# A change to a kernel

A Trainium2 kernel in raw Bass. Each change is traced through the code before it is run; then its result is given, and at the end why.

## The inputs

From the reference program:

~~~python
kernel_name = 'mk_decoder_postln_d1_seqx_r4_370b8a'
~~~

The reference program's inputs, by name, type and shape:

~~~text
x: float32 [2, 512, 1024]
ctx_4096: float32 [2, 1024, 1024]
L0_attn_w_q: float32 [1024, 4096]
L0_attn_w_k: float32 [1024, 1024]
L0_attn_w_v: float32 [1024, 1024]
L0_attn_w_o: float32 [4096, 1024]
L0_attn_w_lq: float32 [1024, 256]
L0_attn_w_lk: float32 [256, 4096]
L0_attn_w_lv: float32 [1024, 4096]
L0_attn_w_lo: float32 [4096, 1024]
L0_xattn_x1_scale: float32 [1]
L0_xattn_x1_zp: float32 [1]
L0_xattn_x2_scale: float32 [1]
L0_xattn_x2_zp: float32 [1]
L0_ffn_weight: float32 [1024, 1024]
~~~

## The kernel

This version passes the check below. Parts that the changes do not touch are left out, as marked.

~~~python
from contextlib import ExitStack
import numpy as np
import concourse.bass as bass
from concourse import mybir
ALU = mybir.AluOpType
ACT = mybir.ActivationFunctionType
F32 = mybir.dt.float32
F32R = mybir.dt.float32r
BF16 = mybir.dt.bfloat16
RMAX = bass.bass_isa.ReduceOp.max
P = 128
B, S, D = 2, 512, 1024
H, KVH, HD = 32, 8, 128
# ... lines 14 to 17 left out
KT = D // P
TT = S // P
N = 512
# ... lines 21 to 26 left out
FP8_MAX, ABS_EPS = 448.0, 1e-12
C_LK, C_KV, C_Q, C_LV, C_PREV, C_OWN, CHUNKS = 0, 2, 6, 14, 22, 30, 38
C_LQ = 4
C_TAIL = 8
PER_BATCH = C_LQ + KVH * CHUNKS + C_TAIL
RAW, SPLIT = 4, 6
AHEAD = 4
RAW_SLOT = [c % 4 if c < 32 else (c - 32) % 3 for c in range(CHUNKS)]
# ... lines 35 to 42 stand in the diff
PT = [(0, 0, 0, 512), (1, 1, 512, 384), (3, 1, 896, 128), (2, 2, 1024, 256)]
SPW = 1280
PT_BANKS = [(0, 0, 512), (1, 512, 512), (2, 1024, 256)]
def positions():
    one = [LQ_POS + c for c in range(C_LQ)] + list(range(CHUNKS)) * KVH + [TAIL_POS + c for c in range(C_TAIL)]
    return one * B
# ... lines 49 to 66 left out
def program(nc, wstream, xt, x, ctxt, wf, cos, sin, mask, ident, quant, out):
    ctx = ExitStack()
    with ctx:
        def sem(name):
            return ctx.enter_context(nc.semaphore(name))
        r_dram = nc.dram_tensor("r_scratch", (2, P, TT, N), F32, kind="Internal").ap()
        q2_dram = nc.dram_tensor("q2_scratch", (2 * B * KT, P, N), BF16, kind="Internal").ap()
        wf_hi_dram, wf_lo_dram = (nc.dram_tensor(n, (2 * KT, P, N), F32, kind="Internal").ap()
                                  for n in ("wf_hi_scratch", "wf_lo_scratch"))
        NT = B * TT
        def sb(name, shape, dt, stack=ctx):
            return stack.enter_context(nc.sbuf_tensor(name, shape, dt))
        cos_sb, sin_sb, mask_sb = (sb(n, [P, S], F32) for n in ("cos_sb", "sin_sb", "mask_sb"))
        ident_sb = sb("ident_sb", [P, P], F32)
        ones, ident_b = sb("ones", [P, P], F32), sb("ident_b", [P, P], BF16)
        row_min, row_sum, row_inv = (sb(n, [P, 2, TT], F32) for n in ("row_min", "row_sum", "row_inv"))
        stats = sb("stats", [P, NT, 2, 6], F32)
        moments = sb("moments", [P, NT, 2], F32)
        spread, shift = sb("spread", [P, NT], F32), sb("shift", [P, NT], F32)
        row_abs = sb("row_abs", [P, NT], F32)
        qv = sb("qv", [P, 4], F32)
        sc = sb("sc", [P, 28], F32)
        q1_sums, q1_shift = sb("q1_sums", [P, NT], F32), sb("q1_shift", [P, NT], F32)
# ... lines 90 to 96 stand in the diff
            k_hi, k_lo = (sb(n, [P, S], F32R, mem) for n in ("k_hi", "k_lo"))
            v_hi, v_lo = (sb(n, [P, TT, HD], F32R, mem) for n in ("v_hi", "v_lo"))
            q_hi, q_lo = (sb(n, [P, HG, S], F32R, mem) for n in ("q_hi", "q_lo"))
            lk_hi, lk_lo = (sb(n, [P, HG, S], F32R, mem) for n in ("lk_hi", "lk_lo"))
            lv_hi, lv_lo = (sb(n, [P, TT, HG * HD], F32R, mem) for n in ("lv_hi", "lv_lo"))
            probs = sb("probs", [P, 2, SPW], F32, mem)
            pT_hi, pT_lo = (sb(n, [P, SPW], F32R, mem) for n in ("pT_hi", "pT_lo"))
            acc = sb("acc", [P, TT, D], F32, mem)
            o_hi, o_lo = (sb(n, [P, UNITS, S], F32R, mem) for n in ("o_hi", "o_lo"))
            w_raw = sb("w_raw", [P, RAW, N], F32, mem)
            w_hi, w_lo = (sb(n, [P, SPLIT, N], F32R, mem) for n in ("w_hi", "w_lo"))
            q1T = sb("q1T", [P, TT, D], BF16, mem)
        def at(kb, name, shape, dt):
            with ExitStack() as mem:
                if kb:
                    sb(f"ahead_of_{name}", [P, 256 * kb], F32, mem)
                return sb(name, shape, dt, mem)
        corr0 = at(106, "corr0", [P, D], F32)
        q1_0, q1f_0 = at(132, "q1_0", [P, TT, D], BF16), at(148, "q1f_0", [P, 2, D], F32)
        q2_0 = at(140, "q2_0a", [P, KT, N], BF16), at(156, "q2_0b", [P, KT, N], BF16)
# ... lines 117 to 120 left out
        parked_0, parked = at(112, "parked_0", [P, D], F32), at(80, "parked", [P, TT - 1, D], F32)
# ... lines 122 to 130 left out
        XS, WS, INV, C1, C2, C3, EPS_AT, W_PART, W_RUN, W_ALL, X_PART, X_ALL, NRZ1 = range(12, 25)
        def col(c):
            return sc[:, c:c + 1]
# ... lines 134 to 138 left out
        BANK_A = [ctx.enter_context(nc.psum_tensor(f"bank_a{i}", [P, N], F32)) for i in range(4)]
        BANK_B = [ctx.enter_context(nc.psum_tensor(f"bank_b{i}", [P, N], F32)) for i in range(4)]
# ... lines 141 to 168 left out
        pT_hi_done, pT_lo_done = sem("pT_hi_done"), sem("pT_lo_done")
        o_ready, o_hi_done, o_lo_done = sem("o_ready"), sem("o_hi_done"), sem("o_lo_done")
        part_ready = sem("part_ready")
        added = sem("added")
# ... lines 173 to 175 left out
        stage_in = sem("stage_in")
        affine = sem("affine")
        piece_clipped = sem("piece_clipped")
# ... lines 179 to 184 stand in the diff
        wf_out, wf_hi_in, wf_lo_in = sem("wf_out"), sem("wf_hi_in"), sem("wf_lo_in")
        cols_added = sem("cols_added")
# ... lines 187 to 207 left out
        def wait(eng, s, value):
            if not isinstance(value, int) or value > 0:
                eng.wait_ge(s, value)
# ... lines 211 to 219 left out
        def _(sp):
            def load(b, g, c, pos, n):
                slot = RAW_SLOT[pos]
                if RAW_BACK[n]:
                    sp.wait_ge(lo_done, chunk(b, g, c) - RAW_BACK[n] + 1)
                row = chunk(0, g, c)
                sp.dma_start(w_raw[:, slot], wstream[row]).then_inc(raw_in[slot], 16)
            def store_split(m):
# ... lines 228 to 260 stand in the diff
            sp.dma_start(qv[:], quant).then_inc(qv_in, 16)
            for quarter in range(4):
                load_x(sp, 0, quarter)
                load(0, 0, quarter - C_LQ, LQ_POS + quarter, chunk(0, 0, quarter - C_LQ))
            for b in range(B):
                last = KVH - 1 if b == B - 1 else KVH
                for c in range(CHUNKS):
                    load(b, 0, c, c, chunk(b, 0, c))
                    if b == 0 and c == 1:
                        for table, src in ((cos_sb, cos), (sin_sb, sin), (ident_sb, ident), (mask_sb, mask)):
                            sp.dma_start(table[:], src).then_inc(consts_in, 16)
                    if b == 0 and c == 16:
                        sp.dma_start(acc[:].rearrange("p t n -> p (t n)"), x[0]).then_inc(acc_in, 16)
                    pieces(b, 0, c)
                with sp.Fori(1, last) as g:
# ... lines 276 to 278 left out
                if b + 1 < B:
                    for c in range(C_TAIL):
                        load(b, KVH, c, TAIL_POS + c, chunk(b, KVH, c))
                    for c in range(C_LQ):
                        load(b + 1, 0, c - C_LQ, LQ_POS + c, chunk(b + 1, 0, c - C_LQ))
            b = B - 1
            for c in range(CHUNKS):
                load(b, KVH - 1, c, c, chunk(b, 1, c))
                pieces(b, KVH - 1, c)
                if c == C_OWN:
                    sp.wait_ge(chunk_used, chunk(b, KVH - 1, C_PREV))
                    sp.wait_ge(wf_out, 32 * (2 * KT - 2))
                    for k in range(KT - 1):
                        load_split(wf_hi, wf_hi_dram, k, wf_hi_in)
            for c in range(C_TAIL // 2):
                load(b, KVH, c, TAIL_POS + c, chunk(b, KVH, c))
            store_split(2 * KT - 1)
            sp.wait_ge(scores_ready, 4 * UNITS * KVH * B)
            for h in range(2):
                sp.dma_start(xs[:, :, N * h:N * (h + 1)], r_dram[h]).then_inc(xs_in, 16)
            sp.wait_ge(wf_out, 32 * 2 * KT)
            load_split(wf_hi, wf_hi_dram, KT - 1, wf_hi_in)
            for c in range(C_TAIL // 2, C_TAIL):
                load(b, KVH, c, TAIL_POS + c, chunk(b, KVH, c))
                for k in (2 * c - C_TAIL, 2 * c - C_TAIL + 1):
                    load_split(wf_lo, wf_lo_dram, k, wf_lo_in)
            sp.wait_ge(chunk_used, B * PER_BATCH)
            sp.wait_ge(q2_out, 16 * 2 * KVH * B)
            for n in range(KT // 2):
                sp.dma_start(q2[:, 2 * n:2 * n + 2].rearrange("p a (h n) -> p (a h) n", h=2),
                             q2_dram[2 * KT * b + 4 * n:2 * KT * b + 4 * n + 4].rearrange("h p n -> p h n")
                             ).then_inc(q2_in, 16)
            for i in range(NT):
                sp.wait_ge(y_done, i + 1)
                sp.dma_start(out[i // TT, i % TT], tile(i)).then_inc(y_out, 16)
            sp.wait_ge(y_out, 16 * NT)
        @block.gpsimd
        def _(pool):
# ... lines 317 to 321 left out
            def add_columns(b, G, j):
                pool.wait_ge(q2_done, 2 * G + j + 1)
                pool.wait_ge(cols_added, 2 * G + j + b + 1)
# ... lines 325 to 331 stand in the diff
                pool.wait_ge(corr_done, 2 * (i // TT) + 2)
                nc.gpsimd.tensor_tensor(acc[:, i % TT], acc[:, i % TT], corr[:], ALU.add).then_inc(corr_added, 1)
            def group(b, g, first):
                G = g + KVH * b
                for c in range(CHUNKS):
                    low(b, g, c, c)
                    if c == 12 and first:
                        wait(pool, colsum_ready, 2 * b)
                        nc.gpsimd.memset(col_part[:], 0.0).then_inc(cols_added, 1)
                    if c in (16, 28):
# ... lines 342 to 349 stand in the diff
                group(b, 0, True)
                with pool.Fori(1, KVH) as g:
                    group(b, g, False)
                for c in range(C_TAIL):
                    low(b, KVH, c, TAIL_POS + c)
# ... lines 355 to 362 left out
        def _(act):
            def high(b, g, c, pos, n):
# ... lines 365 to 369 left out
                nc.scalar.activation(w_hi[:, s], w_raw[:, r], ACT.Copy).then_inc(hi_done, 1)
            def high_ahead(b, g, c, table_g):
                c += AHEAD
                over = CHUNKS if table_g < KVH else C_TAIL
                if c < over:
                    high(b, g, c, c, (table_g, chunk(b, table_g, c)))
                elif table_g < KVH:
                    high(b, g + 1, c - CHUNKS, c - CHUNKS, (table_g + 1, chunk(b, table_g + 1, c - CHUNKS)))
                elif b + 1 < B:
                    c -= C_TAIL + C_LQ
                    high(b + 1, 0, c, LQ_POS + C_LQ + c, (0, chunk(b + 1, 0, c)))
            def split_x(b, quarter):
                if b:
# ... lines 383 to 387 left out
                    elif quarter < 3:
                        load_x(act, b, quarter + 1)
                act.wait_ge(x_in[quarter % 2], 16 * (2 * b + quarter // 2 + 1))
                nc.scalar.activation(xT_hi[:, 2 * quarter:2 * quarter + 2].rearrange("p k n -> p (k n)"),
                                     x_raw[quarter % 2], ACT.Copy).then_inc(x_hi_done, 1)
            def rotated_high(G, i, hi):
                act.wait_ge(rope_sum, ROPES * G + i + 1)
                nc.scalar.activation(hi, rope_a[i % 2], ACT.Copy).then_inc(rope_hi, 1)
# ... lines 396 to 401 left out
            def pT_high(G, u):
                for i, (bank, at, w) in enumerate(PT_BANKS):
                    act.wait_ge(pT_ready, 3 * (UNITS * G + u) + i + 1)
                    nc.scalar.activation(pT_hi[:, at:at + w], BANK_B[bank][:, 0:w], ACT.Copy).then_inc(pT_hi_done, 1)
            def o_high(G, u):
                act.wait_ge(o_ready, UNITS * G + u + 1)
                nc.scalar.activation(o_hi[:, u], BANK_B[3][:], ACT.Copy).then_inc(o_hi_done, 1)
            def root_of_x1(b, t):
                n = TT * b + t
                act.wait_ge(ln_moments, n + 1)
                act.wait_ge(scalars, 1)
# ... lines 413 to 426 stand in the diff
                if i >= TT:
                    act.wait_ge(chunk_used, B * PER_BATCH)
# ... lines 429 to 440 left out
            def add_sums(i):
                act.wait_ge(q1_done, i + 1)
                nc.scalar.activation(q1_shift[:, i:i + 1], q1_sums[:, i:i + 1], ACT.Copy,
# ... lines 444 to 447 left out
            def copy_q1T(i):
# ... lines 449 to 453 left out
                nc.scalar.activation(to, bank[:].bitcast(BF16), ACT.Copy).then_inc(q1T_done, 1)
# ... lines 455 to 460 left out
            def store_r(h):
                act.wait_ge(r_stats, TT * (h + 1))
                act.dma_start(r_dram[h], acc[:, :, N * h:N * (h + 1)]).then_inc(r_out, 16)
            def load_acc(h):
                act.wait_ge(r_out, 16 * (h + 1))
                of = x[1].rearrange("p (t n) -> p t n", t=TT)
                act.dma_start(acc[:, :, N * h:N * (h + 1)], of[:, :, N * h:N * (h + 1)]).then_inc(acc_in, 16)
            def crossed(c):
# ... lines 469 to 480 left out
                    add_sums(2 * (c - 16))
                    add_sums(2 * (c - 16) + 1)
                if c == C_PREV:
                    for t in range(TT):
                        copy_q1T(t)
                if c in (27, 31):
                    store_r((27, 31).index(c))
                if c in (29, 33):
                    load_acc((29, 33).index(c))
            def group(b, g, tg):
                G = g + KVH * b
                for c in range(CHUNKS):
                    high_ahead(b, g, c, tg)
                    if c == 1 and tg:
# ... lines 495 to 497 left out
                    if c == 6:
                        act.wait_ge(chunk_used, chunk(b, g, C_Q))
                        nc.scalar.activation(v_raw, BANK_B[1][:], ACT.Copy).then_inc(v_copied, 1)
                    if c == 7:
                        rotated_high(G, 4, k_hi[:])
                    if c == 9:
                        act.wait_ge(vT_ready, G + 1)
                        nc.scalar.activation(v_hi[:].rearrange("p t n -> p (t n)"), BANK_B[2][:],
                                             ACT.Copy).then_inc(v_hi_done, 1)
                    if c in (8, 19):
                        shift_piece(G, (8, 19).index(c))
# ... lines 509 to 512 left out
                    if c == C_PREV:
                        for t in range(TT):
                            act.wait_ge(*bank_done(lv_ready, G, t, chunk(b, g, C_PREV)))
                            nc.scalar.activation(lv_hi[:, t], BANK_B[t][:], ACT.Copy).then_inc(lv_hi_done, 1)
# ... lines 517 to 522 left out
                    if c > C_PREV + 1:
                        u = (c - C_PREV - 2) // 2
                        if c % 2 == 0:
                            pT_high(G, u)
                        else:
                            o_high(G, u)
# ... lines 529 to 536 stand in the diff
                    for quarter in range(4):
                        split_x(0, quarter)
                        high(0, 0, quarter - C_LQ, LQ_POS + quarter, (0, chunk(0, 0, quarter - C_LQ)))
                for c in range(C_LQ):
                    high(b, 0, c, c, (0, chunk(b, 0, c)))
                for l in range(2):
                    act.wait_ge(*((chunk_used, chunk(b, 0, 0)) if l else (lq_ready, b + 1)))
                    nc.scalar.activation(lq_hi[:, l], BANK_A[l][:], ACT.Copy).then_inc(lq_hi_done, 1)
# ... lines 545 to 548 left out
                if b + 1 < B:
                    for c in range(C_TAIL):
# ... lines 551 to 563 left out
            def x2T_high(i):
                for half in range(2):
                    act.wait_ge(x2T_ready, 2 * i + half + 1)
                    nc.scalar.activation(x2T_hi[i // TT][:, i % TT, N * half:N * (half + 1)],
                                         BANK_B[2 * (i % 2) + half][:], ACT.Copy).then_inc(x2T_hi_done, 1)
            def park(t):
                act.wait_ge(ffn_ready, 2 * t + 2)
                for half in range(2):
                    nc.scalar.activation(product_of(t)[:, N * half:N * (half + 1)],
                                         BANK_A[2 * (t % 2) + half][:], ACT.Copy).then_inc(ffn_parked, 1)
            b = B - 1
# ... lines 575 to 629 left out
        def _(dve):
            def rotate(G, i, bank, ready):
# ... lines 632 to 635 left out
                nc.vector.tensor_tensor(a, bank[:], cos_sb[:], ALU.mult)
                nc.vector.tensor_tensor(r[0:64], bank[64:128], sin_sb[64:128], ALU.mult)
                nc.vector.tensor_tensor(r[64:128], bank[0:64], sin_sb[0:64], ALU.mult).then_inc(rope_read, 1)
# ... lines 639 to 643 left out
            def mask_scores(G, u):
                for i, (_, bank, at, w) in enumerate(TRI):
                    col = at - N * bank
                    dve.wait_ge(scores_ready, 4 * (UNITS * G + u) + (1, 3, 3, 4)[i])
                    dve.sem_inc(scores_seen, 1)
                    nc.vector.tensor_tensor_reduce(
                        out=probs[:, u % 2, at:at + w], in0=BANK_B[bank][:, col:col + w],
                        in1=mask_sb[:, N - w:N], scale=-SCALE, scalar=3.4e38, op0=ALU.add, op1=ALU.min,
                        accum_out=row_min[:, u % 2, i:i + 1]).then_inc(masked, 1)
            def normalise(G, u):
# ... lines 654 to 656 left out
                for i, (_, _, at, w) in enumerate(TRI):
                    part = probs[:, u % 2, at:at + w]
                    nc.vector.tensor_scalar(part, part, row_inv[:, u % 2, i:i + 1], None,
                                            ALU.mult).then_inc(normed, 1)
            def pT_low(G, u):
                for i, (bank, at, w) in enumerate(PT_BANKS):
                    dve.wait_ge(pT_hi_done, 3 * (UNITS * G + u) + i + 1)
                    nc.vector.tensor_tensor(pT_lo[:, at:at + w], BANK_B[bank][:, 0:w],
                                            pT_hi[:, at:at + w].bitcast(F32), ALU.subtract).then_inc(pT_lo_done, 1)
            def o_low(G, u):
                dve.wait_ge(o_hi_done, UNITS * G + u + 1)
                nc.vector.tensor_tensor(o_lo[:, u], BANK_B[3][:], o_hi[:, u].bitcast(F32),
                                        ALU.subtract).then_inc(o_lo_done, 1)
            def add_part(b, p, half, used, first):
                if first:
                    dve.wait_ge(acc_in, 16 * (b + 1 + (half if b else 0)))
                for t in range(TT):
                    dve.wait_ge(*bank_done(part_ready, p, t, used))
                    if not first:
                        dve.wait_ge(added, 4 * (p - 2) + t + 1)
                    where = acc[:, t, N * half:N * (half + 1)]
                    nc.vector.tensor_tensor(where, BANK_A[t][:], where, ALU.add).then_inc(added, 1)
            def quantise_piece(b, G, j):
                n = 2 * G + j
                dve.wait_ge(affine, n + 1)
                nc.vector.tensor_scalar(stage[:], stage[:], QMIN, QMAX, ALU.max, ALU.min).then_inc(piece_clipped, 1)
                dve.wait_ge(piece_clipped, n + 1)
                wait(dve, q2_out, 16 * n)
                dve.wait_ge(cols_added, n + b + 1)
                nc.vector.tensor_scalar(stage_q[:], stage[:], ROUND, col(RZ2), ALU.add,
# ... lines 687 to 704 stand in the diff
                nc.vector.tensor_scalar(at_i, at_i, QMAX, ROUND, ALU.min, ALU.add).then_inc(q1_rounded, 1)
            def cross_residual(t, half):
                n = TT * half + t
                dve.wait_ge(cross_ready, n + 1)
                dve.wait_ge(corr_added, t + 1)
                where = acc[:, t, N * half:N * (half + 1)]
                nc.vector.scalar_tensor_tensor(out=where, in0=BANK_A[t][:], scalar=col(S12), in1=where,
                                               op0=ALU.mult, op1=ALU.add).then_inc(cross_summed, 1)
            def half_stats_of_r(t, half):
                dve.wait_ge(cross_summed, TT * half + t + 1)
                nc.vector.bn_stats(stats[:, t, half], acc[:, t, N * half:N * (half + 1)]).then_inc(r_stats, 1)
            def half_stats_of_x1(b, t, half):
                n = TT * b + t
                dve.wait_ge(added, 4 * (4 * KVH * (b + 1) - 2 + half) + t + 1)
                nc.vector.bn_stats(stats[:, n, half], acc[:, t, N * half:N * (half + 1)]).then_inc(ln_stats, 1)
# ... lines 720 to 724 left out
            def layernorm_of_x1(b, t):
                n = TT * b + t
                dve.wait_ge(ln_root, n + 1)
                nc.vector.reciprocal(spread[:, n:n + 1], spread[:, n:n + 1]).then_inc(ln_inv, 1)
# ... lines 729 to 734 stand in the diff
                tiles = [(BANK_A[h], bank_done(lk_ready, G, h, chunk(b, g, C_KV)), lk_hi[:, h], lk_lo[:, h]) for h in range(HG)]
                tiles += [(BANK_B[0], (kv_ready, G + 1), k_hi[:], k_lo[:])]
                tiles += [(BANK_A[h], bank_done(q_ready, G, h, chunk(b, g, C_LV)), q_hi[:, h], q_lo[:, h]) for h in range(HG)]
                for i in range(ROPES):
                    bank, ready, hi, lo = tiles[i]
                    rotate(G, i, bank, ready)
                    if i == 1 and not first:
# ... lines 742 to 744 left out
                    if i == HG:
                        rotated_low(G, i, hi, lo)
                        dve.wait_ge(v_hi_done, G + 1)
                        nc.vector.tensor_tensor(v_lo[:].rearrange("p t n -> p (t n)"), BANK_B[2][:],
# ... lines 749 to 754 stand in the diff
                        for t in range(TT):
                            layernorm_of_x1(b - 1, t)
                        round_x1(0)
                        round_x1(1)
                    if i == HG + 1 and first and b:
# ... lines 760 to 766 left out
                                            ALU.subtract).then_inc(lv_lo_done, 1)
                mask_scores(G, 0)
# ... lines 769 to 782 stand in the diff
                        add_part(b, p + u // 2, u // 2 - 2, chunk(b, g, C_PREV + 4 + 2 * u), first)
                    if u + 1 < UNITS:
# ... lines 785 to 795 stand in the diff
                nc.vector.tensor_tensor(xT_lo[:, k].rearrange("p k n -> p (k n)"), x_raw[quarter % 2],
                                        xT_hi[:, k].bitcast(F32).rearrange("p k n -> p (k n)"),
# ... lines 798 to 803 left out
            def fp8_scale(c, biggest):
                link(nc.vector.tensor_scalar(col(c), biggest, ABS_EPS, None, ALU.max))
                link(nc.vector.reciprocal(col(c), col(c)))
                link(nc.vector.tensor_scalar(col(c), col(c), FP8_MAX, None, ALU.mult))
            def correct(b, half):
                corr = corr1 if b else corr0
                dve.wait_ge(colsum_ready, 2 * b + half + 1)
                nc.vector.tensor_scalar(corr[:, N * half:N * (half + 1)], BANK_B[2 + half][:], col(C1), col(C2),
                                        ALU.mult, ALU.add).then_inc(corr_done, 1)
            s1, z1, s2, z2 = (qv[:, c:c + 1] for c in range(4))
            for b in range(B):
                if b == 0:
# ... lines 816 to 822 left out
                    for z, zc, rz, d, nd in ((z1, Z1, RZ1, D1, ND1), (z2, Z2, RZ2, D2, ND2)):
# ... lines 824 to 827 left out
                        link(nc.vector.tensor_scalar(col(nd), col(d), -1.0, None, ALU.mult))
                    link(nc.vector.tensor_scalar(col(NRZ1), col(RZ1), -1.0, None, ALU.mult))
                    link(nc.vector.tensor_tensor(col(S12), s1, s2, ALU.mult))
                    link(nc.vector.tensor_tensor(col(KD), col(D1), col(D2), ALU.mult))
                    link(nc.vector.tensor_scalar(col(KD), col(KD), float(SC), None, ALU.mult))
                    link(nc.vector.tensor_tensor(col(C1), col(ND1), col(S12), ALU.mult))
                    link(nc.vector.tensor_tensor(col(C2), col(KD), col(S12), ALU.mult))
                    nc.vector.tensor_tensor(col(C3), col(ND2), col(S12), ALU.mult).then_inc(scalars, 1)
# ... lines 836 to 844 left out
                if b:
                    dve.wait_ge(w_all, 1)
                    fp8_scale(WS, col(W_ALL))
# ... lines 848 to 853 left out
                if b + 1 < B:
# ... lines 855 to 862 left out
            def moments_of(i, n):
                for half in range(2):
                    link(nc.vector.bn_stats(stats[:, i, half], tile(i)[:, N * half:N * (half + 1)]))
                nc.vector.bn_aggr(moments[:, i], stats[:, i].rearrange("p a n -> p (a n)")).then_inc(moments_ready, 1)
            def layernorm(i, n, done):
                dve.wait_ge(roots_ready, n + 1)
                link(nc.vector.reciprocal(spread[:, i:i + 1], spread[:, i:i + 1]))
                nc.vector.tensor_scalar(tile(i), tile(i), moments[:, i, 0:1], spread[:, i:i + 1],
                                        ALU.subtract, ALU.mult).then_inc(done, 1)
            def shift_of(i):
                dve.wait_ge(roots_ready, i + 1)
                link(nc.vector.reciprocal(spread[:, i:i + 1], spread[:, i:i + 1]))
                nc.vector.tensor_scalar(shift[:, i:i + 1], moments[:, i, 0:1], spread[:, i:i + 1], -1.0,
                                        ALU.mult, ALU.mult).then_inc(shifts_ready, 1)
            def largest_x2(i):
                dve.wait_ge(x2_done, i + 1)
                link(nc.vector.tensor_reduce(row_abs[:, i:i + 1], tile(i), mybir.AxisListType.X, ALU.max,
                                             apply_absolute_value=True))
            def x2T_low(i):
                for half in range(2):
                    dve.wait_ge(x2T_hi_done, 2 * i + half + 1)
                    part = slice(N * half, N * (half + 1))
# ... lines 885 to 887 left out
            def late_residual(t):
                i = TT + t
                dve.wait_ge(corr_added, i + 1)
                for half in range(2):
                    dve.wait_ge(cross_ready, 2 * i + half + 1)
                    where = acc[:, t, N * half:N * (half + 1)]
                    nc.vector.scalar_tensor_tensor(out=where, in0=BANK_B[2 + half][:], scalar=col(S12), in1=where,
                                                   op0=ALU.mult, op1=ALU.add).then_inc(cross_summed, 1)
                dve.wait_ge(cross_summed, 2 * i + 2)
                moments_of(i, i)
            def finish_parked(t):
                dve.wait_ge(ffn_parked, 2 * t + 2)
                link(nc.vector.scalar_tensor_tensor(out=tile(t), in0=product_of(t), scalar=col(INV), in1=tile(t),
                                                    op0=ALU.mult, op1=ALU.add))
                moments_of(t, NT + t)
            def finish(i):
                for half in range(2):
                    dve.wait_ge(ffn_ready, 2 * i + half + 1)
                    where = tile(i)[:, N * half:N * (half + 1)]
                    nc.vector.scalar_tensor_tensor(out=where, in0=BANK_A[2 * (i % 2) + half][:], scalar=col(INV),
                                                   in1=where, op0=ALU.mult, op1=ALU.add).then_inc(ffn_read, 1)
                dve.wait_ge(ffn_read, 2 * (i - TT) + 2)
                moments_of(i, NT + i)
            b = B - 1
# ... lines 912 to 952 left out
            nc.vector.tensor_reduce(col(X_PART), row_abs[:], mybir.AxisListType.X, ALU.max).then_inc(x_max, 1)
# ... lines 954 to 975 left out
        def _(pe):
# ... lines 977 to 985 left out
            def scores(G, u):
# ... lines 987 to 991 left out
                else:
                    pe.wait_ge(pT_lo_done, 3 * (UNITS * G + u - 1))
                for i, (qt, bank, at, w) in enumerate(TRI):
# ... lines 995 to 999 left out
                    col = at - N * bank
# ... lines 1001 to 1003 left out
            def transposes(G, u):
                if u + 1 < UNITS:
                    pe.wait_ge(masked, 4 * (UNITS * G + u + 2))
                else:
                    pe.wait_ge(pT_lo_done, 3 * (UNITS * G + u))
                pe.wait_ge(normed, 4 * (UNITS * G + u + 1))
                row = {qt: at for qt, _, at, _ in TRI}
                for kt, bank, at, _ in PT:
                    for qt in range(kt, TT):
                        src, dst = row[qt] + P * kt, at - N * bank + P * (qt - kt)
# ... lines 1014 to 1017 left out
            def values(G, u):
                h = 2 * (u // 4) + u % 2
                pe.wait_ge(pT_lo_done, 3 * (UNITS * G + u + 1))
                if u == 0:
                    pe.wait_ge(v_lo_done, G + 1)
                    pe.wait_ge(lv_lo_done, TT * G + TT)
                else:
                    pe.wait_ge(o_lo_done, UNITS * G + u)
                for kt, _, at, w in sorted(PT):
                    if u % 4 < 2:
                        v = v_hi[:, kt], v_lo[:, kt]
                    else:
                        v = lv_hi[:, kt, HD * h:HD * (h + 1)], lv_lo[:, kt, HD * h:HD * (h + 1)]
                    p = pT_hi[:, at:at + w], pT_lo[:, at:at + w]
                    last = product(BANK_B[3][:, P * kt:N], v, p, kt == 0, kt == TT - 1)
                last.then_inc(o_ready, 1)
            def split(b, g, c):
                pe.wait_ge(lo_done, chunk(b, g, c) + 1)
            def output(b, g, c, pos, i, p, base, free):
                half, u = i // 4, i % 4
                split(b, g, c)
                for t in range(TT):
                    if u == 0:
                        pe.wait_ge(*(free(t) if half == 0 else (added, 4 * p + t + 1)))
                    o = o_hi[:, base + u, P * t:P * (t + 1)], o_lo[:, base + u, P * t:P * (t + 1)]
                    last = product(BANK_A[t][:], o, weights(pos, 0, N), u == 0, u == 3)
                    if t == TT - 1:
                        last.then_inc(chunk_used, 1)
                    elif u == 3:
                        last.then_inc(part_ready, 1)
# ... lines 1048 to 1076 left out
            def group(b, g, first):
                G = g + KVH * b
                p = 4 * KVH * b + 4 * g - 2
                for l in range(2):
                    split(b, g, C_LK + l)
                    for h in range(HG):
                        if l == 0 and not first:
                            pe.wait_ge(added, 4 * (p - 1) + h + 1)
# ... lines 1085 to 1088 left out
                        elif l == 1:
                            last.then_inc(lk_ready, 1)
                if not first:
                    values(G - 1, UNITS - 1)
                if not (first and b == 0):
                    pe.wait_ge(pT_lo_done, 3 * UNITS * G)
# ... lines 1095 to 1104 left out
                for k in range(KT):
                    split(b, g, C_Q + k)
                    for h in range(HG):
# ... lines 1108 to 1113 left out
                        elif k == KT - 1:
                            last.then_inc(q_ready, 1)
                    if k == 2:
                        pe.wait_ge(v_copied, G + 1)
                        if b == 0 and first:
                            pe.wait_ge(consts_in, 64)
                        if b and first:
# ... lines 1121 to 1125 left out
                for k in range(KT):
                    split(b, g, C_LV + k)
                    for t in range(TT):
                        if k == 0:
                            held = ((rope_read, ROPES * G + HG + 1), (v_copied, G + 1), (v_lo_done, G + 1),
                                    (o_lo_done, UNITS * G))[t]
                            wait(pe, *held)
                        last = product(BANK_B[t][:], xk(k, P * t, P * (t + 1)), weights(C_LV + k, 0, N),
# ... lines 1134 to 1136 left out
                        elif k == KT - 1:
# ... lines 1138 to 1140 left out
                def prev(i):
                    if first:
                        return skip(b, g, C_PREV + i)
                    if i == 0:
                        pe.wait_ge(o_lo_done, UNITS * G)
                    output(b, g, C_PREV + i, C_PREV + i, i, p, 4, queries_out)
                def own(i):
                    if i < 4:
                        pe.wait_ge(o_lo_done, UNITS * G + i + 1)
                    free = queries_out if first else (lambda t: (added, 4 * (p + 1) + t + 1))
                    if first and b:
# ... lines 1152 to 1165 stand in the diff
                scores(G, 1)
                for u in range(UNITS):
                    if u < UNITS - 1:
                        part(2 * u + 2)
                    transposes(G, u)
                    if u < UNITS - 1:
                        part(2 * u + 3)
# ... lines 1173 to 1178 stand in the diff
                    for k in (2 * c, 2 * c + 1):
                        if k % 2 == 0:
                            pe.wait_ge(x_lo_done, 4 * b + k // 2 + 1)
                        for l in range(2):
                            if k == 0 and b:
                                pe.wait_ge(added, 4 * (4 * KVH * b - 1) + l + 1)
# ... lines 1185 to 1191 left out
                if b:
                    pe.wait_ge(added, 4 * 4 * KVH * b)
                    pe.wait_ge(pT_lo_done, 3 * UNITS * KVH * b)
                    pe.wait_ge(tables, 1)
                    column_sums(0)
# ... lines 1197 to 1208 stand in the diff
                    if i >= 2:
                        pe.wait_ge(x2T_lo_done, 2 * (i - 2) + half + 1)
                    for k in range(4):
                        last = nc.tensor.transpose(BANK_B[2 * (i % 2) + half][:, P * k:P * (k + 1)],
                                                   tile(i)[:, P * (4 * half + k):P * (4 * half + k + 1)],
                                                   ident_sb[:])
                    last.then_inc(x2T_ready, 1)
            def cross_product(t):
# ... lines 1217 to 1221 left out
                for half in range(2):
                    if t:
                        pe.wait_ge(cross_summed, 2 * (i - 1) + half + 1)
                    for k in range(KT):
                        last = nc.tensor.matmul(BANK_B[2 + half][:], q1T_1[:, i % 2, P * k:P * (k + 1)],
                                                q2[:, k, N * half:N * (half + 1)], start=k == 0, stop=k == KT - 1)
                    last.then_inc(cross_ready, 1)
            def ffn(i, half):
# ... lines 1230 to 1233 left out
                if i < 2:
                    pe.wait_ge(added, 4 * (4 * KVH * B - 1) + 2 * i + half + 1)
                elif i < TT + 2:
# ... lines 1237 to 1239 left out
                part = slice(N * half, N * (half + 1))
                for k in range(KT):
                    x2 = tuple(x[i // TT][:, i % TT, P * k:P * (k + 1)] for x in (x2T_hi, x2T_lo))
                    last = product(BANK_A[2 * (i % 2) + half][:], x2, (wf_hi[:, k, part], wf_lo[:, k, part]),
# ... lines 1244 to 1255 stand in the diff
            ffn(0, 1)
            pe.wait_ge(x2T_lo_done, 2 * TT)
# ... lines 1258 to 1285 left out
_OUT = (B, S, D)
def kernel(x, ctx_4096, L0_attn_w_q, L0_attn_w_k, L0_attn_w_v, L0_attn_w_o, L0_attn_w_lq, L0_attn_w_lk,
           L0_attn_w_lv, L0_attn_w_lo, L0_xattn_x1_scale, L0_xattn_x1_zp, L0_xattn_x2_scale,
           L0_xattn_x2_zp, L0_ffn_weight):
    import concourse.bacc as bacc
# ... lines 1291 to 1293 left out
    wq, wlv, wlk = rows(L0_attn_w_q, N), rows(L0_attn_w_lv, N), rows(L0_attn_w_lk, N)
    wk, wv = rows(L0_attn_w_k, HD), rows(L0_attn_w_v, HD)
    wo, wlo = rows(L0_attn_w_o, N), rows(L0_attn_w_lo, N)
# ... lines 1297 to 1299 left out
    chunks = list(np.asarray(L0_attn_w_lq).reshape(C_LQ, 2, P, LAT).transpose(0, 2, 1, 3).reshape(C_LQ, P, N))
# ... lines 1301 to 1308 left out
    xt = x.transpose(0, 2, 1).reshape(B, KT, P, S).transpose(0, 2, 1, 3).reshape(B, P, KT * S)
    xr = x.reshape(B, TT, P, D).transpose(0, 2, 1, 3).reshape(B, P, TT * D)
# ... lines 1311 to 1318 left out
    def halves(w):
        return np.asarray(w).reshape(-1, P, 2, N).transpose(0, 2, 1, 3).reshape(-1, P, N)
    arrays = {
        "wstream": np.stack(chunks), "xt": xt, "x": xr,
# ... lines 1323 to 1329 stand in the diff
        args[name] = nc.dram_tensor(name, a.shape, mybir.dt.from_np(a.dtype), kind="ExternalInput").ap()
    out = nc.dram_tensor("out", (B, TT, P, D), F32, kind="ExternalOutput").ap()
    program(nc, args["wstream"], args["xt"], args["x"], args["ctx"], args["wf"], args["cos"], args["sin"],
            args["mask"], args["ident"], args["quant"], out)
    r = run_bass_kernel_spmd(nc, [arrays], core_ids=[0])
    return r.results[0]["out"].reshape(B, S, D)
~~~

## The check

Each version is built for the chip and then run in the instruction-level simulator with its race detector on. The run must end, and the outputs must be finite and agree with the reference within bounds. A version can fail by a data race, a semaphore race, a deadlock, NaN or inf, wrong values, a read of memory that it has not written, or a refusal by the build. The simulator fills memory that was never written with NaN and refuses most reads of bytes that still belong to an earlier tile.

## Change 1, to the kernel above

~~~diff
--- before.py
+++ after.py
@@ -35,8 +35,8 @@
 SPLIT_SLOT = [c % 6 if c < 18 else (c - 18) % 5 for c in range(CHUNKS)]
 LQ_POS, TAIL_POS = 8, 0
 FIRST_PARTS = [(0, 1), (2, 3), (4, 5), (6,), (7,), (8,), (), (9,), (), (10,), (), (11,), (12,), (13,), (14,), (15,)]
-NEXT_PARTS = [(0, 1), (2, 3), (4, 5), (6,), (7,), (), (), (8,), (9,), (), (10,), (11,), (12,), (13,), (14,), (15,)]
-CROSS_PARTS = {1: (0, 0), 2: (0, 1), 4: (1, 0), 5: (1, 1)}
+NEXT_PARTS = [(0,), (1,), (2, 3), (4,), (5, 6), (7, 8), (), (9,), (), (10,), (), (11,), (12,), (13,), (14,), (15,)]
+CROSS_PARTS = {1: (0, 0), 2: (0, 1), 3: (1, 0), 4: (1, 1)}
 UNITS = 8
 ROPES = 2 * HG + 1
 TRI = [(3, 0, 0, 512), (2, 1, 512, 384), (0, 1, 896, 128), (1, 2, 1024, 256)]
@@ -90,7 +90,7 @@
         stage = sb("stage", [P, N], F32)
         stage_q = sb("stage_q", [P, N], BF16)
         col_part = sb("col_part", [P, 2, N], F32)
-        piece_hi = sb("piece_hi", [P, N], F32R)
+        stage_w, piece_hi = sb("stage_w", [P, N], F32), sb("piece_hi", [P, N], F32R)
         with ExitStack() as mem:
             xT_hi, xT_lo = (sb(n, [P, KT, S], F32R, mem) for n in ("xT_hi", "xT_lo"))
             lq_hi, lq_lo = (sb(n, [P, 2, S], F32R, mem) for n in ("lq_hi", "lq_lo"))
@@ -179,6 +179,7 @@
         q2_done = sem("q2_done")
         q2_out = sem("q2_out")
         piece_turn = sem("piece_turn")
+        wf_in = sem("wf_in")
         w_part_done, w_run_done = sem("w_part_done"), sem("w_run_done")
         w_scaled = sem("w_scaled")
         w_clipped, piece_hi_done, piece_lo_done = sem("w_clipped"), sem("piece_hi_done"), sem("piece_lo_done")
@@ -228,33 +229,38 @@
                 sp.wait_ge(piece_lo_done, m + 1)
                 sp.sem_inc(piece_turn, 1)
                 sp.dma_start(wf_hi_dram[m], piece_hi[:].bitcast(F32)).then_inc(wf_out, 16)
-                sp.dma_start(wf_lo_dram[m], stage[:]).then_inc(wf_out, 16)
+                sp.dma_start(wf_lo_dram[m], stage_w[:]).then_inc(wf_out, 16)
+            def load_wf(b, g, j):
+                G = g + KVH * b
+                if b == 0:
+                    wait(sp, w_part_done, 2 * G + j)
+                elif j or not isinstance(g, int) or g:
+                    sp.wait_ge(wf_out, 64 * g + 32 * j)
+                else:
+                    sp.wait_ge(w_part_done, 2 * KVH)
+                sp.sem_inc(piece_turn, 1)
+                sp.dma_start(stage_w[:], wf[2 * g + j]).then_inc(wf_in, 16)
             def pieces(b, g, c):
                 G = g + KVH * b
+                if c == 0 and b and not (isinstance(g, int) and g == 0):
+                    store_split(2 * g - 1)
                 if c == 1:
-                    if b == 0:
-                        wait(sp, w_part_done, 2 * G)
-                    elif isinstance(g, int) and g == 0:
-                        sp.wait_ge(w_part_done, 2 * KVH)
-                    else:
-                        store_split(2 * g - 1)
-                        sp.wait_ge(wf_out, 64 * g)
+                    wait(sp, q2_done, 2 * G)
                     sp.sem_inc(piece_turn, 1)
                     sp.dma_start(stage[:], ctxt[2 * G]).then_inc(stage_in, 16)
-                if c in (14, 26):
-                    j = (14, 26).index(c)
+                if c == 4:
+                    load_wf(b, g, 0)
+                if c in (14, 30):
+                    j = (14, 30).index(c)
                     sp.wait_ge(q2_done, 2 * G + j + 1)
                     sp.sem_inc(piece_turn, 1)
                     sp.dma_start(q2_dram[2 * G + j], stage_q[:]).then_inc(q2_out, 16)
-                    sp.dma_start(stage[:], wf[2 * g] if j else ctxt[2 * G + 1]).then_inc(stage_in, 16)
-                if c == 34:
-                    if b == 0:
-                        sp.wait_ge(w_part_done, 2 * G + 1)
-                    else:
-                        store_split(2 * g)
-                        sp.wait_ge(wf_out, 64 * g + 32)
-                    sp.sem_inc(piece_turn, 1)
-                    sp.dma_start(stage[:], wf[2 * g + 1]).then_inc(stage_in, 16)
+                    if j == 0:
+                        sp.dma_start(stage[:], ctxt[2 * G + 1]).then_inc(stage_in, 16)
+                if c == 22 and b:
+                    store_split(2 * g)
+                if c == 25:
+                    load_wf(b, g, 1)
             def load_split(to, of, k, s):
                 sp.dma_start(to[:, k].bitcast(F32).rearrange("p (h n) -> p h n", h=2),
                              of[2 * k:2 * k + 2].rearrange("h p n -> p h n")).then_inc(s, 16)
@@ -325,7 +331,7 @@
                 nc.gpsimd.tensor_tensor(col_part[:, j], col_part[:, j], stage_q[:], ALU.add).then_inc(cols_added, 1)
             def piece_low(m):
                 pool.wait_ge(piece_hi_done, m + 1)
-                nc.gpsimd.tensor_tensor(stage[:].bitcast(F32R), stage[:], piece_hi[:].bitcast(F32),
+                nc.gpsimd.tensor_tensor(stage_w[:].bitcast(F32R), stage_w[:], piece_hi[:].bitcast(F32),
                                         ALU.subtract).then_inc(piece_lo_done, 1)
             def add_corr(i, corr):
                 pool.wait_ge(sums_added, i + 1)
@@ -342,8 +348,8 @@
                         add_columns(b, G, (16, 28).index(c))
                     if b and first and C_PREV <= c < C_PREV + TT:
                         add_corr(c - C_PREV, corr0)
-                    if b and c in (33, 37):
-                        piece_low(2 * g + (33, 37).index(c))
+                    if b and c in (17, 33):
+                        piece_low(2 * g + (17, 33).index(c))
             for b in range(B):
                 for c in range(C_LQ):
                     low(b, 0, c - C_LQ, LQ_POS + c)
@@ -413,14 +419,14 @@
                 nc.scalar.activation(spread[:, n:n + 1], moments[:, n, 1:2], ACT.Sqrt,
                                      bias=col(EPS_AT)).then_inc(ln_root, 1)
             def shift_piece(G, j):
-                act.wait_ge(stage_in, 16 * (4 * G + j + 1))
+                act.wait_ge(stage_in, 16 * (2 * G + j + 1))
                 act.wait_ge(scalars, 1)
                 nc.scalar.activation(stage[:], stage[:], ACT.Identity, bias=qv[:, 3:4],
                                      scale=col(IS2)).then_inc(affine, 1)
             def piece_high(m):
                 act.wait_ge(w_clipped, m + 1)
                 wait(act, wf_out, 32 * m)
-                nc.scalar.activation(piece_hi[:], stage[:], ACT.Copy).then_inc(piece_hi_done, 1)
+                nc.scalar.activation(piece_hi[:], stage_w[:], ACT.Copy).then_inc(piece_hi_done, 1)
             def shift_x1(i):
                 to = q1f_0 if i < TT else q1f
                 act.wait_ge(ln_done, i + 1)
@@ -529,8 +535,8 @@
                             exponentials(G, u + 2) if u + 2 < UNITS else None
                         if b and not tg:
                             crossed(c)
-                        if b and c in (29, 35):
-                            piece_high(2 * g + (29, 35).index(c))
+                    if b and c in (12, 29):
+                        piece_high(2 * g + (12, 29).index(c))
                 pT_high(G, UNITS - 1)
             for b in range(B):
                 if b == 0:
@@ -687,18 +693,18 @@
                                         ALU.subtract).then_inc(q2_done, 1)
             def largest_weight(G, j):
                 m = 2 * G + j
-                dve.wait_ge(stage_in, 16 * (4 * G + 3 + j))
+                dve.wait_ge(wf_in, 16 * (m + 1))
                 wait(dve, w_run_done, m)
-                nc.vector.tensor_reduce(col(W_PART), stage[:], mybir.AxisListType.X, ALU.max,
+                nc.vector.tensor_reduce(col(W_PART), stage_w[:], mybir.AxisListType.X, ALU.max,
                                         apply_absolute_value=True).then_inc(w_part_done, 1)
                 dve.wait_ge(w_part_done, m + 1)
                 nc.vector.tensor_tensor(col(W_RUN), col(W_RUN), col(W_PART), ALU.max).then_inc(w_run_done, 1)
             def clip_weights(g, j):
                 m = 2 * g + j
-                dve.wait_ge(stage_in, 16 * (4 * (g + KVH) + 3 + j))
-                nc.vector.tensor_scalar(stage[:], stage[:], col(WS), FP8_MAX, ALU.mult, ALU.min).then_inc(w_scaled, 1)
+                dve.wait_ge(wf_in, 16 * (2 * KVH + m + 1))
+                nc.vector.tensor_scalar(stage_w[:], stage_w[:], col(WS), FP8_MAX, ALU.mult, ALU.min).then_inc(w_scaled, 1)
                 dve.wait_ge(w_scaled, m + 1)
-                nc.vector.tensor_scalar(stage[:], stage[:], -FP8_MAX, None, ALU.max).then_inc(w_clipped, 1)
+                nc.vector.tensor_scalar(stage_w[:], stage_w[:], -FP8_MAX, None, ALU.max).then_inc(w_clipped, 1)
             def round_x1(i):
                 at_i = (q1f_0 if i < TT else q1f)[:, i % 2]
                 dve.wait_ge(q1_shifted, i + 1)
@@ -729,6 +735,11 @@
                 dve.wait_ge(ln_inv, n + 1)
                 nc.vector.tensor_scalar(acc[:, t], acc[:, t], moments[:, n, 0:1], spread[:, n:n + 1],
                                         ALU.subtract, ALU.mult).then_inc(ln_done, 1)
+            def weight_piece(b, g, j):
+                if b == 0:
+                    largest_weight(g, j)
+                else:
+                    clip_weights(g, j)
             def group(b, g, first):
                 G = g + KVH * b
                 p = 4 * KVH * b + 4 * g - 2
@@ -749,6 +760,7 @@
                                                 v_hi[:].bitcast(F32).rearrange("p t n -> p (t n)"),
                                                 ALU.subtract).then_inc(v_lo_done, 1)
                         quantise_piece(b, G, 0)
+                        weight_piece(b, g, 0)
                     if i == HG and first and b:
                         for t in range(TT):
                             moments_of_x1(b - 1, t)
@@ -769,14 +781,12 @@
                 normalise(G, 0)
                 mask_scores(G, 1)
                 for u in range(UNITS):
+                    if u < 2 and first and b:
+                        for t in range(TT):
+                            cross_residual(t, u)
                     pT_low(G, u)
                     if u + 1 < UNITS:
                         normalise(G, u + 1)
-                    if u in (0, 2) and first and b:
-                        for t in range(TT):
-                            cross_residual(t, u // 2)
-                        for t in range(TT):
-                            half_stats_of_r(t, u // 2)
                     if u in (0, 2) and not first:
                         add_part(b, p + u // 2, u // 2, chunk(b, g, C_PREV + 4 + 2 * u), False)
                     if u in (4, 6):
@@ -785,11 +795,11 @@
                         o_low(G, u)
                     if u + 2 < UNITS:
                         mask_scores(G, u + 2)
-                    if u in (1, 4):
-                        if b == 0:
-                            largest_weight(G, (1, 4).index(u))
-                        else:
-                            clip_weights(g, (1, 4).index(u))
+                    if u in (2, 3) and first and b:
+                        for t in range(TT):
+                            half_stats_of_r(t, u - 2)
+                    if u == 1:
+                        weight_piece(b, g, 1)
             def x_low(b, quarter):
                 dve.wait_ge(x_hi_done, 4 * b + quarter + 1)
                 k = slice(2 * quarter, 2 * quarter + 2)
@@ -1152,14 +1162,14 @@
                         free = lambda t: (cross_summed, TT + t + 1)
                     output(b, g, C_OWN + i, C_OWN + i, i, p + 2, 0, free)
                 def part(slot):
-                    for i in ((NEXT_PARTS if b else FIRST_PARTS)[slot] if first else (slot,)):
-                        prev(i) if i < 8 else own(i - 8)
                     if first and b and slot == 0:
                         for t in range(TT):
                             pe.wait_ge(*queries_out(t))
                             transpose_q1(t)
                     if first and b and slot in CROSS_PARTS:
                         early_cross(*CROSS_PARTS[slot])
+                    for i in ((NEXT_PARTS if b else FIRST_PARTS)[slot] if first else (slot,)):
+                        prev(i) if i < 8 else own(i - 8)
                 part(0)
                 scores(G, 0)
                 part(1)
@@ -1173,6 +1183,9 @@
                         values(G, u)
                     if u + 2 < UNITS:
                         scores(G, u + 2)
+            def last_output(b, i):
+                p = 4 * KVH * (b + 1) - 2
+                output(b, KVH, i, TAIL_POS + i, i, p, 4, lambda t: (added, 4 * (p - 1) + t + 1))
             for b in range(B):
                 for c in range(C_LQ):
                     split(b, 0, c - C_LQ)
@@ -1197,12 +1210,15 @@
                 group(b, 0, True)
                 with pe.Fori(1, KVH) as g:
                     group(b, g, False)
-                values(KVH * (b + 1) - 1, UNITS - 1)
-                p = 4 * KVH * (b + 1) - 2
-                pe.wait_ge(o_lo_done, UNITS * KVH * (b + 1))
+                for i in range(C_TAIL // 2):
+                    if i == 2:
+                        values(KVH * (b + 1) - 1, UNITS - 1)
+                    if i in (0, 3):
+                        pe.wait_ge(o_lo_done, UNITS * KVH * (b + 1) - (0 if i else 1))
+                    last_output(b, i)
                 if b + 1 < B:
-                    for i in range(C_TAIL):
-                        output(b, KVH, i, TAIL_POS + i, i, p, 4, lambda t: (added, 4 * (p - 1) + t + 1))
+                    for i in range(C_TAIL // 2, C_TAIL):
+                        last_output(b, i)
             def transpose_x2(i):
                 pe.wait_ge(x2_done, i + 1)
                 for half in range(2):
@@ -1244,12 +1260,11 @@
                                    k == 0, k == KT - 1)
                 last.then_inc(ffn_ready, 1)
             b = B - 1
-            for i in range(C_TAIL):
-                output(b, KVH, i, TAIL_POS + i, i, p, 4, lambda t: (added, 4 * (p - 1) + t + 1))
-                if i == 3:
-                    pe.wait_ge(pT_lo_done, 3 * UNITS * KVH * B)
-                    transpose_x2(0)
-                    transpose_x2(1)
+            pe.wait_ge(pT_lo_done, 3 * UNITS * KVH * B)
+            transpose_x2(0)
+            transpose_x2(1)
+            for i in range(C_TAIL // 2, C_TAIL):
+                last_output(b, i)
                 if i in (5, 6):
                     transpose_x2(i - 3)
             ffn(0, 0)
@@ -1323,7 +1338,7 @@
         "ctx": halves(ctx_4096), "wf": halves(L0_ffn_weight),
         "cos": cos, "sin": sin, "mask": mask, "ident": np.eye(P, dtype=np.float32), "quant": quant,
     }
-    nc = bacc.Bacc("TRN2", target_bir_lowering=False, num_devices=1, dynamic_dma_scratch_size=1024)
+    nc = bacc.Bacc("TRN2", target_bir_lowering=False, num_devices=1, dynamic_dma_scratch_size=512)
     args = {}
     for name, a in arrays.items():
         arrays[name] = np.ascontiguousarray(a)
~~~

### Trace

1. Hunks in order.
 - NEXT_PARTS and CROSS_PARTS: slots of batch 1's first group change; the cross products move to slots 1, 2, 3, 4 (BANK_A).
 - `stage_w`, a new [P, 512] F32 buffer, and the semaphore `wf_in`.
 - SP: `load_wf` fills stage_w at c = 4 and 25; ctxt loads stay in stage at c = 1 and 14; q2 stores at c = 14 and 30; `store_split` at c = 0 and 22.
 - Pool: `piece_low` on stage_w at c = 17, 33.
 - ACT: the stage_in count becomes `2 * G + j + 1`; `piece_high` at c = 12, 29.
 - DVE: weight pieces use wf_in and move to i == HG and u == 1; `cross_residual` moves to the head of u = 0, 1; `half_stats_of_r` moves to the end of u = 2, 3.
 - PE: cross work precedes a slot's outputs; the tail is split through `last_output`.
 - DMA scratch 1024 to 512.

2. Space. With HG = 4, the printed `mem` buffers add to xT 32 KiB, lq 8, k 4, v 4, q 16, lk 16, lv 16, probs 10, pT 10, acc 16, o 32, w_raw 8, w_hi/lo 24, q1T 8: 204 KiB = 208896 bytes. The persistent ones come to cos/sin/mask 6144, ident and ones 1024, ident_b 256, small tables about 832, stage 2048, stage_q 1024, col_part 4096, piece_hi 2048: about 17472. Adding stage_w 2048 gives 228416, and with 512 of scratch 228928. The Trainium skill gives 224 KiB active, 229376 bytes. About 448 bytes remain, so it fits on the printed sizes; 1024 of scratch would not have fitted. The `at` regions shift together with `mem`.

3. stage and stage_in. Does a ctxt load overwrite live data? At c = 1, `wait(sp, q2_done, 2 * G)` requires the preceding quantisation, the last reader of stage. At c = 14 the wait is for 2G+1. Two loads per group give 16*(2G+1) and 16*(2G+2), matching `shift_piece`. stage_q is guarded by `wait(dve, q2_out, 16 * n)`, so moving the second store to c = 30 closes by value.

4. stage_w, batch 0. For G = 0, j = 0 there is no wait and no earlier user. For j = 1 the wait is w_part_done 1; for G = 3, j = 0 it is 6. `largest_weight` waits wf_in 16*(m+1). Each load follows the reduction of the previous piece. The initial write of W_RUN is in left-out lines.

5. stage_w, batch 1. Piece 0 loads after w_part_done 16. Piece m then loads after wf_out 32*m (64g + 32j), when both stores of piece m-1 have landed. The clip waits wf_in 16*(16+m+1), then come piece_high (w_clipped m+1), piece_low (piece_hi_done m+1) and the store (piece_lo_done m+1). The last group has an integer g = 7: store 13 at c = 0, store 14 at c = 22, load 15 after wf_out 480. The later wait of 448 at C_OWN is already passed. Store 15 follows the tail loads. All pieces have an owner.

6. Could ACT stall at c = 12 on w_clipped 2g+1? The DVE clip sits at i == HG, needing shift_piece at c = 8, v_hi at c = 9 and, in the first group, Pool's memset at c = 12. Pool's low(12) needs high(12), issued by ACT at c = 8. None of this needs ACT beyond c = 9. At c = 29, piece_high needs the DVE clip at u = 1; `o_high(G, 2)` just before it already implies that DVE has passed u = 1. Both placements progress.

7. PE slots in batch 1's first group (G = 8). Slots 1 and 2 produce cross_ready for half 0; the DVE consumes it at the head of u = 0, before pT_low(0). Slot 3 precedes values(0), slot 4 precedes transposes(1), and both need only half 0's sums. own(0) moves to slot 5, after values(0), and waits cross_summed 5 to 8 from DVE's u = 1 head, whose cross products are in slots 3 and 4. Skipped chunks 26, 27, 28 were split by ACT at c = 22, 23, 24, ahead of slots 3 and 4. No cycle lies here.

8. Who waits on the moved `half_stats_of_r`? Its increments feed r_stats. ACT's `store_r` has `act.wait_ge(r_stats, TT * (h + 1))`, and `crossed` calls it by `if c in (27, 31): store_r((27, 31).index(c))`. The diff leaves that line alone. So at c = 27 in batch 1's first group, where `b and not tg` holds, ACT waits r_stats 4.

9. When does r_stats reach 4? Only half 0's four bn_stats supply it. Formerly they ran in DVE iteration u = 0. Now `if u in (2, 3) and first and b` runs half u - 2 at the end of u = 2. That iteration first executes `pT_low(G, 2)`, with `dve.wait_ge(pT_hi_done, 3 * (UNITS * G + u) + i + 1)`: for G = 8, u = 2, i = 0 the value is 3*66 + 1 = 199.

10. Who raises pT_hi_done to 199? ACT's `pT_high(G, u)` runs on even c with u = (c - C_PREV - 2)//2 = (c - 24)//2: c = 24 is u = 0, c = 26 is u = 1, c = 28 is u = 2. After c = 26 the count is 3*66 = 198. The 199th needs ACT at c = 28, but ACT stands at c = 27 in store_r(0). Could another path call pT_high early? The only other printed call is `pT_high(G, UNITS - 1)` after the loop, for u = 7, consistent with c = 38 being outside it. The wait belongs to ACT's own stream, ahead of the DMA that it issues, so later ACT instructions cannot pass.

11. The circle: ACT at c = 27 waits for DVE's end of u = 2; DVE's start of u = 2 waits for ACT at c = 28. Values and timing do not matter; it is met on every schedule. store_r(1) at c = 31 would be sound, since u = 3 needs pT_high(3) at c = 30. Only half 0 closes the loop.

12. Remaining places. The tail runs outputs 0 to 2 before `o_lo_done ... - 0`; their first wait is one short of all eight units, values(7) is issued at i = 2, and i = 3 waits for the full count before reading unit 7. transpose_x2(0) and (1) now precede outputs 4 to 7, after pT_lo_done 3*64. Nothing there precedes the circle.

13. Weighing. Buffers, counts and space close on the printed lines. The r_stats wait at ACT c = 27 against DVE u = 2 is a certain cyclic wait, met in batch 1's first group. The forecast is a hang.

Verdict before the run: it deadlocks (chance of passing: 3 in 100).

### Result

The version deadlocked.

~~~text
DeadlockException: Deadlock detected!
simulate(): machine quiescent with 21 timeline(s) still parked — deadlock:
  core 0 I-1630: parked on SemWait { wait: SyncWait { sync_type: semaphore, id: 110, ant_name: Some("hi_done"), wait_mode: sem_ge_imm, wait_value: Some(353), wait_reg: None }, receive_overhead_ns: 35 }
  core 0 I-3099: parked on SemWait { wait: SyncWait { sync_type: semaphore, id: 187, ant_name: Some("r_stats"), wait_mode: sem_ge_imm, wait_value: Some(4), wait_reg: None }, receive_overhead_ns: 4 }
  core 0 I-5455: parked on SemWait { wait: SyncWait { sync_type: semaphore, id: 137, ant_name: Some("pT_hi_done"), wait_mode: sem_ge_imm, wait_value: Some(199), wait_reg: None }, receive_overhead_ns: 7 }
[cut]
~~~

## Trying a fix

Steps 8 to 11 found this fault. The message's `r_stats` 4 is ACT's `store_r(0)` at c = 27, and `pT_hi_done` 199 is DVE's `pT_low(G, 2)`. `hi_done` 353 belongs to chunk 32, whose `high` waits for c = 28. The message is cut after three timelines.

~~~diff
--- before.py
+++ after.py
@@ -796,7 +796,7 @@
                     if u + 2 < UNITS:
                         mask_scores(G, u + 2)
-                    if u in (2, 3) and first and b:
+                    if u in (1, 3) and first and b:
                         for t in range(TT):
-                            half_stats_of_r(t, u - 2)
+                            half_stats_of_r(t, u // 2)
                     if u == 1:
                         weight_piece(b, g, 1)
~~~

DVE was parked at unit 2, so it had finished unit 1; half 0's four statistics now sit there and raise `r_stats` to 4 before that wait. Half 1 stays at unit 3, whose `pT_high` and `o_high` precede `store_r(1)`. Each `cross_residual` still comes before its statistics, and no count or space total changes. The risk is a second fault after this group, in the reload of `acc`, the split tail or left-out waits that the hang hid. Chance of passing: 80 in 100.

The patched version passed the check.

The run confirms that the circle is gone and that no second fault hid behind it in the simulator; the patched version was not run on a chip. The patch cures the fault. Half 0's statistics give up one unit of the postponement. The reading of `hi_done` 353 as chunk 32 guesses at the left-out `chunk`. Holding `store_r(0)` until c = 29 is another likely place, not run.

## Why change 1 failed

The deciding rule comes from the code: each engine's stream runs in order, so a wait closes a circle when its count is supplied only behind a later instruction of its own stream. Before the change, half 0's four `bn_stats` ran in DVE's u = 0, after `pT_low(G, 0)`, whose counts ACT gives at c = 24, ahead of `store_r(0)`. The Trainium skill's debugging page lists unsatisfiable semaphore waits as a cause of hangs, so a chip would hang too.

The trace in hindsight. The forecast was right, and steps 8 to 11 decided it.

Step 12 is false in "after pT_lo_done 3*64": `3 * UNITS * KVH * B` is 3 * 128 = 384. Its close, "Nothing there precedes the circle", is false too: batch 0 runs the changed tail before batch 1's first group, though the deadlock shows that it got past it. Step 5 is also false in "Store 15 follows the tail loads": `store_split(2 * KT - 1)` stands after the first four of the eight, and the last four come later; its finding that every piece has an owner is untouched. Recounted as sound: 228928 bytes in step 2, the values 448 and 480 in step 5, and 198 and 199 in step 10.

Steps 7 and 4 lean on left-out lines, the body of `early_cross` and the first write of W_RUN. The patched version keeps the `stage_w` and tail changes, so its run bears out the outcome of steps 2 to 6 and 12 for the simulator only.

To carry over. When a block is moved to a later iteration on one engine, find every wait on its semaphore on the other engines, and check that no wait which the moved block now stands behind is supplied by instructions standing behind those waits.
